# A change to a kernel

A Trainium2 kernel in raw Bass. Each change is traced through the code before it is run; then its result is given, and at the end why.

## The inputs

The reference program's inputs, by name, type and shape:

~~~text
x: float32 [8, 512, 256]
cond_1024: float32 [8, 256]
mask_BxS_bk1: bool [8, 512]
L0_cond_Wq: float32 [256, 256]
L0_cond_bq: float32 [256]
L0_cond_Wk: float32 [256, 256]
L0_cond_bk: float32 [256]
L0_cond_Wv: float32 [256, 256]
L0_cond_bv: float32 [256]
L0_cond_Wo: float32 [256, 256]
L0_cond_bo: float32 [256]
L0_cond_Wln1: float32 [256, 512]
L0_cond_bln1: float32 [512]
L0_cond_Wln2: float32 [256, 512]
L0_cond_bln2: float32 [512]
L0_cond_W1: float32 [256, 1024]
L0_cond_b1: float32 [1024]
L0_cond_W2: float32 [1024, 256]
L0_cond_b2: float32 [256]
L1_cond_W_mod: float32 [256, 1536]
L1_cond_b_mod: float32 [1536]
L1_cond_W_qkv: float32 [256, 3072]
L1_cond_W_out: float32 [1024, 256]
L1_cond_b_out: float32 [256]
L1_cond_W1: float32 [256, 1024]
L1_cond_b1: float32 [1024]
L1_cond_W2: float32 [1024, 256]
L1_cond_b2: float32 [256]
L2_cond_qkv_w: float32 [768, 256]
L2_cond_qkv_b: float32 [768]
L2_cond_proj_w: float32 [256, 256]
L2_cond_proj_b: float32 [256]
L2_cond_fc1_w: float32 [1024, 256]
L2_cond_fc1_b: float32 [1024]
L2_cond_fc2_w: float32 [256, 1024]
L2_cond_fc2_b: float32 [256]
L2_cond_ada_w: float32 [1536, 256]
L2_cond_ada_b: float32 [1536]
L3_cond_norm1_w: float32 [256]
L3_cond_norm1_b: float32 [256]
L3_cond_norm2_w: float32 [256]
L3_cond_norm2_b: float32 [256]
L3_cond_adaln1_W: float32 [256, 768]
L3_cond_adaln1_b: float32 [768]
L3_cond_adaln2_W: float32 [256, 768]
L3_cond_adaln2_b: float32 [768]
L3_cond_in_proj_W: float32 [256, 1024]
L3_cond_conv_w: float32 [512, 1, 4]
L3_cond_conv_b: float32 [512]
L3_cond_x_proj_W: float32 [512, 80]
L3_cond_dt_proj_W: float32 [16, 512]
L3_cond_dt_proj_b: float32 [512]
L3_cond_A_log: float32 [512, 32]
L3_cond_Dp: float32 [512]
L3_cond_out_proj_W: float32 [512, 256]
L3_cond_w1: float32 [256, 384]
L3_cond_w2: float32 [256, 384]
L3_cond_w3: float32 [384, 256]
~~~

## The kernel

This version passes the check below. Parts that the changes do not touch are left out, as marked.

~~~python
import concourse.bass as bass
from concourse import mybir
import math
from contextlib import ExitStack
from dataclasses import dataclass
FP32 = mybir.dt.float32
FP32R = mybir.dt.float32r
BF16 = mybir.dt.bfloat16
U8 = mybir.dt.uint8
ALU = mybir.AluOpType
ACT = mybir.ActivationFunctionType
AX = mybir.AxisListType
P = 128
B, T, D = 8, 512, 256
KEPT = 2
# ... lines 16 to 18 left out
GH = 4
# ... lines 20 to 25 left out
HD = 16
# ... lines 27 to 29 left out
DI = 2 * D
IC = DI // P
NS = 32
DTR = D // 16
NJ = 2
HB = P // NJ
DTL = NS
# ... lines 37 to 41 left out
class Semaphores:
# ... lines 43 to 47 left out
        self.each, self.batch = dict(each), 0
        self.lacking = dict(lacking)
    def __getitem__(self, name):
        return self.of[name]
# ... lines 52 to 58 stand in the diff
        self.region = {name: n for n, (_, _, names) in enumerate(regions) for name in names.split()}
        self.next = [start for start, _, _ in regions]
        self.end = [end for _, end, _ in regions]
    def __call__(self, name, shape, dt):
# ... lines 63 to 66 left out
        assert self.next[n] <= self.end[n], (self.tag, name, self.next[n], self.end[n])
# ... lines 68 to 71 left out
class First:
    S: object
    load: object
# ... lines 75 to 77 left out
    scaled: object
# ... lines 79 to 81 left out
    scale: int
# ... lines 83 to 110 left out
    def modulate(self, nc, act, c, of):
# ... lines 112 to 114 left out
        nc.scalar.activation(self.hT[:, c, :], of, ACT.Identity, bias=self.cur[:, self.shift + c:self.shift + c + 1],
                             scale=self.cur[:, self.scale + c:self.scale + c + 1]).then_inc(self.S["hT"], 1)
# ... lines 117 to 123 left out
class Norm:
    def __init__(self, sb, S, ident, half, eps):
        self.S, self.ident, self.half, self.eps = S, ident, half, eps
# ... lines 127 to 135 left out
        S = self.S
# ... lines 137 to 141 left out
    def scaled(self, nc, dve, x, n):
        S = self.S
        dve.wait_ge(*S.at("rstd", n + 1))
        if n or S.batch:
            dve.wait_ge(*S.at("hT_filled", DC * n))
        for t in range(TT):
            nc.vector.tensor_scalar(self.xn[:, t, :], x[:, t, :], self.mv[:, n, t, 0:1], self.rs[:, n, t:t + 1],
                                    ALU.subtract, ALU.mult).then_inc(S["xn"], 1)
    def gpsimd(self, nc, pool, n):
        S = self.S
# ... lines 152 to 157 left out
        S = self.S
# ... lines 159 to 164 left out
    def scalar(self, nc, act, n, banks, hT, cur, scale, shift):
        S = self.S
        for c in range(DC):
            act.wait_ge(*S.at("hT_filled", DC * n + c + 1))
            nc.scalar.activation(hT[:, c, :], banks[c], ACT.Identity, bias=cur[:, shift + c:shift + c + 1],
                                 scale=cur[:, scale + c:scale + c + 1]).then_inc(S["hT"], 1)
class NormAhead:
    def __init__(self, norm, consts, sb, hT, mod0, n_mod, scale, shift):
        self.norm, self.x, self.mod, self.hT = norm, consts["x"], consts["mod"], hT
        self.mod0, self.n_mod, self.scale, self.shift = mod0, n_mod, scale, shift
# ... lines 175 to 180 left out
    def scaled(self, nc, dve, b, n):
        self.norm.scaled(nc, dve, self.of(b), n)
# ... lines 183 to 191 left out
    def first(self, nc, banks):
# ... lines 193 to 208 left out
        self.S, self.mod, self.columns = S, mod, columns
        self.rows = sb("gate_rows", [P, len(columns), D], FP32)
        self.dram = nc.dram_tensor(f"{tag}_gates_dram", (B, len(columns), D), FP32, kind="Internal").ap()
# ... lines 212 to 223 left out
def residual(nc, dve, S, banks, bias, gate, tmp, x_b, n, filled):
    steps = (bias is not None) + (gate is not None) + 1
# ... lines 226 to 237 left out
    dve.wait_ge(*S.at("res", 2 * steps * (n + 1)))
AHEAD_AT = 5
def mlp_tensor(nc, pe, S, banks, hT, w1, w2, g, norm, ahead=None):
# ... lines 241 to 255 left out
    for t in range(TT):
# ... lines 257 to 259 left out
        if t % 2:
            last.then_inc(S["down_filled"], 1)
# ... lines 262 to 267 left out
class Modulation:
    FIRST, REST = range(0, MOD1), range(MOD1, MODS)
    def __init__(self, nc, consts, io, sb, banks):
# ... lines 271 to 280 left out
        sem = nc.alloc_semaphore
# ... lines 282 to 372 left out
def narrow_attention_layer(nc, consts, io, tag, mod0, eps, masked, spill, pool_of, regions):
# ... lines 374 to 398 left out
    if True:
        sb = Arena(nc, tag, regions)
# ... lines 401 to 424 left out
        scratch = nc.dram_tensor(f"{tag}_parts_dram", (DC, 2, P, SPLIT, T), BF16, kind="Internal").ap()
# ... lines 426 to 431 left out
        S = Semaphores(pool_of, LN_SEMS + [
            "load", "ones", "ones_in", "late", "cur", "gate_out", "gate_rows", "qk_filled", "v_filled", "qk", "part1", "rest", "part2",
            "part3", "v", "parts_out0", "parts_out1", "parts_out2", "parts_out3", "stacks0", "stacks1", "valid_in",
            "mask_in", "max_filled", "max_taken", "max_high", "max_low", "max_turned", "max_rows", "st_filled",
            "exp", "av", "oT", "turned", "rec", "normed", "oT_norm", "y_filled", "res", "up_filled", "gelu",
            "down_filled", "mlp_out", "mlp_res"], {
# ... lines 438 to 451 left out
        LOADS, LATE = 6, 5 + 2 * GH
        def load(sp):
            for to, of in ((wq, "wq"), (wk, "wk"), (wv, "wv")):
                sp.dma_start(to[:, :, :], io[tag + of].rearrange("(c p) n -> p c n", p=P)).then_inc(S["load"], 16)
            sp.dma_start(bqk[:, 0:DC], io[tag + "bq"]).then_inc(S["load"], 16)
            sp.dma_start(bqk[:, DC:2 * DC], io[tag + "bk"]).then_inc(S["load"], 16)
            sp.dma_start(bv[:, :], io[tag + "bv"].unsqueeze(0).broadcast_to([P, D])).then_inc(S["load"], 16)
        def late_sync(sp):
            for to, of in ((w1, "w1"), (w2, "w2")):
                sp.dma_start(to[:, :, :], io[tag + of].rearrange("(c p) n -> p c n", p=P)).then_inc(S["late"], 16)
            for to, of in ((bo, "bo"), (b2, "b2")):
                sp.dma_start(to[:, :], io[tag + of].unsqueeze(0).broadcast_to([P, D])).then_inc(S["late"], 16)
            sp.dma_start(b1[:, :], io[tag + "b1"]).then_inc(S["late"], 16)
# ... lines 465 to 467 left out
            for j in range(GH):
                for k in range(2):
                    row = (2 * j + k) * HD
                    sp.dma_start(wo[row:row + HD, :, :], wo_v[j, k]).then_inc(S["late"], 16)
        def valid_sync(sp, b):
            if masked:
                sp.dma_start(pm[:, :], io["valid"][bass.ds(b, 1), :].broadcast_to([P, T])).then_inc(S["valid_in"], 16)
# ... lines 475 to 602 left out
        def first_tensor_project(pe):
            pe.wait_ge(*S.at("load", 16 * LOADS))
# ... lines 605 to 621 left out
        def first_vector_stats(dve):
            dve.wait_ge(*S.at("load", 16 * LOADS))
# ... lines 624 to 658 left out
        first = First(
# ... lines 660 to 861 left out
        def scalar_batch(act, b, F):
# ... lines 863 to 866 left out
            for n in range(0, TILES, 2):
# ... lines 868 to 870 left out
                nc.scalar.activation(probs[:, n % SLOTS:n % SLOTS + 2, :], pair(n), ACT.Exp,
                                     scale=float(HD) ** -0.5).then_inc(S["exp"], 1)
# ... lines 873 to 905 left out
            if more:
                for k in range(2):
                    act.wait_ge(*S.at("down_filled", k + 1))
# ... lines 909 to 912 left out
        def tensor_batch(pe, b, F):
# ... lines 914 to 959 left out
            if b == 0:
                pe.wait_ge(*S.at("late", 16 * LATE))
# ... lines 962 to 1008 left out
            for t in range(TT):
                for j in range(MC):
# ... lines 1011 to 1013 left out
                    if t % 2 and j == MC - 1:
                        last.then_inc(S["down_filled"], 1)
# ... lines 1016 to 1056 left out
def wide_attention_layer(nc, consts, io, tag, mod0, eps, pool_of, regions):
# ... lines 1058 to 1060 left out
    PAIRS = H // 2
    UNITS = PAIRS * TT
# ... lines 1063 to 1066 left out
    LEAD_PAIRS = 2
# ... lines 1068 to 1073 left out
    if True:
        sb = Arena(nc, tag, regions)
# ... lines 1076 to 1092 left out
        S = Semaphores(pool_of, LN_SEMS + [
            "load", "late", "cur", "gate_out", "gate_rows", "proj_filled", "proj", "st_filled", "neg_max", "exp", "rec",
            "normed", "tr_filled0", "tr_filled1", "probs_T0", "probs_T1", "av", "oT", "y_filled", "res", "up_filled",
            "gelu", "down_filled"], {
            "cur_ahead": 1, "stats": 2 * TT, "aggr": 2 * TT, "var_eps": 2, "rstd": 2, "xn": 2 * TT, "hT_filled": 2 * DC,
            "hT": 2 * DC, "cur": 1, "gate_rows": 16, "proj_filled": PROJ, "proj": PROJ,
# ... lines 1099 to 1106 left out
        QK, TR, PV, PROJ_BANK = 0, 4, 6, 7
        UP_BANKS = (2, 3, 4, 5)
        def load(sp):
            for to, of in ((wq, "wq"), (wk, "wk"), (wv, "wv")):
                sp.dma_start(to[:, :, :], io[tag + of].rearrange("(c p) n -> p c n", p=P)).then_inc(S["load"], 16)
        def late_sync(sp):
            for to, of in ((wo, "wo"), (w1, "w1"), (w2, "w2")):
                sp.dma_start(to[:, :, :], io[tag + of].rearrange("(c p) n -> p c n", p=P)).then_inc(S["late"], 16)
            for to, of in ((bo, "bo"), (b2, "b2")):
                sp.dma_start(to[:, :], io[tag + of].unsqueeze(0).broadcast_to([P, D])).then_inc(S["late"], 16)
            sp.dma_start(b1[:, :], io[tag + "b1"]).then_inc(S["late"], 16)
        def project(pair, which, to):
# ... lines 1119 to 1123 left out
            else:
                both = slice(pair // 2 * 2 * P, (pair // 2 + 1) * 2 * P)
# ... lines 1126 to 1147 left out
        def take_max(u):
            both = psum[:, QK + 2 * (u % 2):QK + 2 * (u % 2) + 2, :]
# ... lines 1150 to 1163 left out
        def first_tensor_project(pe):
            pe.wait_ge(*S.at("load", 16 * 3))
# ... lines 1166 to 1193 left out
        first = First(
# ... lines 1195 to 1199 left out
        pair_of = lambda m: (m // 3 + LEAD_PAIRS) % PAIRS
# ... lines 1201 to 1284 left out
        def scalar_batch(act, b, F):
# ... lines 1286 to 1295 left out
            for u in range(UNITS):
# ... lines 1297 to 1309 left out
                if u in AHEAD_AT_UNIT and more:
# ... lines 1311 to 1313 left out
                    nc.scalar.activation(hT[:, c, :], bank[PROJ_BANK], ACT.Identity,
                                         bias=ahead.cur[:, shift1 + c:shift1 + c + 1],
                                         scale=ahead.cur[:, scale1 + c:scale1 + c + 1]).then_inc(S["hT"], 1)
# ... lines 1317 to 1342 left out
        def tensor_batch(pe, b, F):
# ... lines 1344 to 1405 left out
            for u in range(0, UNITS, 2):
                both = (u, u + 1)
# ... lines 1408 to 1424 left out
            if b == 0:
                pe.wait_ge(*S.at("late", 16 * 6))
# ... lines 1427 to 1448 left out
            if more:
                pe.wait_ge(*S.at("proj", PROJ - 2))
                project(pair_of(PROJ - 1), (PROJ - 1) % 3, proj_bank(PROJ - 1))
# ... lines 1452 to 1476 left out
            for t in range(TT):
                for j in range(MC):
# ... lines 1479 to 1481 left out
                    if t % 2 and j == MC - 1:
                        last.then_inc(S["down_filled"], 1)
# ... lines 1484 to 1518 left out
        return first, body
def mamba_layer(nc, consts, io, tag, mod0, eps, spilled, store, store_half, pool_of, regions):
    ident, ones, mod, x = consts["ident"], consts["ones"], consts["mod"], consts["x"]
    shift1, scale1, gate1, shift2, scale2, gate2 = (k * DC for k in range(6))
    n_mod = 6 * DC
    PAD = TAPS - 1
# ... lines 1525 to 1535 stand in the diff
    pool_scaled = lambda groups: sum(pool_ops(k) for k in range(2, min(groups + 1, 2 * GROUPS))) \
        + (pool_ops(0) + pool_ops(1) if groups == UNITS // IC else 0)
# ... lines 1538 to 1544 stand in the diff
    ROWS = DTL + 2 * NS
    dt_rows = (slice(0, DTL), slice(2 * NS, 2 * NS + DTL))
    c_rows = (slice(DTL, DTL + NS), slice(0, NS))
    b_rows = (slice(DTL + NS, DTL + 2 * NS), slice(NS, 2 * NS))
# ... lines 1549 to 1556 stand in the diff
        xpw = sb("xproj", [P, IC, DTL + ROWS], FP32)
        dtw = sb("dtw", [ROWS, DI], FP32)
        wout = sb("wout", [P, IC, D], FP32)
        w1, w2 = sb("w1", [P, DC, HID], FP32), sb("w2", [P, DC, HID], FP32)
# ... lines 1561 to 1563 left out
        a_neg = sb("a_neg", [P, GROUPS, IC, 2], FP32)
# ... lines 1565 to 1568 left out
        dtx_T = sb("dtx_T", [P, 2, TT, DI], FP32)
        b_T = sb("b_T", [P, 2, TT, NS], FP32)
        dt_rep = sb("dt_rep", [P, 2, IC, 2, T], FP32)
        mid_st, mid_mv = sb("mid_stats", [P, TT, 6], FP32), sb("mid_mean_var", [P, TT, 2], FP32)
        mid_ve, mid_rs, mid_bias = (sb(n, [P, TT], FP32) for n in ("mid_var_eps", "mid_rstd", "mid_bias"))
        S = Semaphores(pool_of, LN_SEMS + [
            "zeroed", "load", "load_a", "a_neg", "gather", "late", "cur", "gate_out", "gate_rows", "pads", "in_filled", "in_taken", "tap0", "taps", "xs",
            "dc_filled", "dc", "bT_filled", "bT", "c_out", "dt_filled", "dt", "y_first", "y_init", "dtx",
            "dtxT_filled", "dtxT_fwd", "dtxT_back", "zero", "c_rep", "dtxB", "dtxB_pool", "dtxB_vec", "decay", "bx_filled", "scan",
            "hc", "hc_last", "norm_bias", "mlp_add", "y_sum", "y_added", "gated", "y_filled", "res", "up_filled", "tanh", "silu", "prod",
            "down_filled"], {
            "cur_ahead": 1, "stats": 2 * TT, "aggr": 2 * TT, "var_eps": 2, "rstd": 2, "xn": 2 * TT, "hT_filled": 2 * DC,
# ... lines 1581 to 1588 stand in the diff
        s_spill, s_out, x_dram = spilled
        s_dt_rep = [nc.alloc_semaphore(f"{tag}_dt_rep{c}") for c in range(IC)]
        PER_CHUNK = 16 * 2 * NJ
        dt_rep_of = lambda b: PER_CHUNK * (b + 1)
        s_dt_back = nc.alloc_semaphore(f"{tag}_dt_back")
# ... lines 1594 to 1604 left out
        c_dram = nc.dram_tensor(f"{tag}_c_dram", (2, NS, T), FP32, kind="Internal").ap()
# ... lines 1606 to 1608 left out
        dc = sb("dt_and_c", [ROWS, 2, T], FP32)
        gates = Gates(nc, tag, sb, S, mod, [mod0 + gate1, mod0 + gate2])
        tmp = sb("res_tmp", [P, 2, 2, D], FP32)
        x_slot = lambda b: x[:, b % KEPT, :, :]
        hT_mlp = x[:, KEPT + 3, :, :].rearrange("p (c u) d -> p c (u d)", c=DC)
        mlp_tmp = x[:, KEPT + 3, :, :].rearrange("p (k u) d -> p k u d", k=2)
        hid = x[:, KEPT + 4:KEPT + 6, :, :].rearrange("p b t d -> p (b t d)")[:, 0:HC * T].rearrange("p (j t) -> p j t", t=T)
        xp = sb("x_padded", [P, IC, T + 2 * PAD], FP32)
# ... lines 1617 to 1623 stand in the diff
        hc_rest = sb("hc", [P, HCS - 3, 2, T], FP32)
        def hc_of(i):
            n = i % HCS
            if n >= 3:
                return hc_rest[:, n - 3, :, :]
            return x[:, KEPT + n, :, :].rearrange("p (s u) d -> p s (u d)", s=2)
        def zero_gpsimd(pool):
            nc.gpsimd.memset(xpw[:, :, :], 0.0).then_inc(S["zeroed"], 1)
            nc.gpsimd.memset(dtw[:, :], 0.0).then_inc(S["zeroed"], 1)
        def load(sp):
            sp.dma_start(win[:, :, :], io[tag + "win"].rearrange("(c p) n -> p c n", p=P)).then_inc(S["load"], 16)
            sp.dma_start(cw[:, :, :], io[tag + "conv_w"].rearrange("(c p) k -> p c k", p=P)).then_inc(S["load"], 16)
            sp.dma_start(cb[:, :], io[tag + "conv_b"]).then_inc(S["load"], 16)
            xpv = io[tag + "xp"].rearrange("(c p) n -> p c n", p=P)
            sp.wait_ge(*S.at("zeroed", 2))
            sp.dma_start(xpw[:, :, c_rows[0]], xpv[:, :, DTR + NS:DTR + 2 * NS]).then_inc(S["load"], 16)
            sp.dma_start(xpw[:, :, b_rows[0]], xpv[:, :, DTR:DTR + NS]).then_inc(S["load"], 16)
            for w, col in ((0, 0), (1, ROWS)):
                sp.dma_start(xpw[:, :, col:col + DTR], xpv[:, :, 0:DTR]).then_inc(S["load"], 16)
                sp.dma_start(dtw[dt_rows[w].start:dt_rows[w].start + DTR, :], io[tag + "dtw"]).then_inc(S["load"], 16)
        LOADS = 9
        def late_sync(sp):
            for to, of in ((wout, "wout"), (w1, "w1"), (w2, "w2"), (w3, "w3")):
                sp.dma_start(to[:, :, :], io[tag + of].rearrange("(c p) n -> p c n", p=P)).then_inc(S["late"], 16)
# ... lines 1648 to 1650 left out
        def negative_a(act):
            act.wait_ge(*S.at("load_a", 48))
            nc.scalar.activation(a_neg[:, :, :, :], a_neg[:, :, :, :], ACT.Exp).then_inc(S["a_neg"], 1)
            act.wait_ge(*S.at("a_neg", 1))
            nc.scalar.activation(a_neg[:, :, :, :], a_neg[:, :, :, :], ACT.Copy, scale=-1.0).then_inc(S["a_neg"], 1)
# ... lines 1656 to 1663 stand in the diff
                nc.scalar.activation(dtx_B[:, (k + 1) % 2, t, :, j, :],
                                     dtx_T[:, w, t, :].rearrange("p (b d) -> p b d", d=HB), ACT.Copy,
                                     scale=b_T[:, w, t, NJ * g + j:NJ * g + j + 1]).then_inc(S["dtxB"], 1)
        def scale_last(k, ops):
            w, g, _ = split(k * IC)
            for op in ops:
                t, j = op // NJ, op % NJ
                nc.gpsimd.tensor_scalar(dtx_B[:, (k + 1) % 2, t, :, j, :],
                                        dtx_T[:, w, t, :].rearrange("p (b d) -> p b d", d=HB),
                                        b_T[:, w, t, NJ * g + j:NJ * g + j + 1], 1.0,
                                        ALU.mult, ALU.mult).then_inc(S["dtxB_pool"], 1)
        def scale_first(dve):
            w, g, _ = split(0)
            for op in range(VEC_OPS):
                t, j = op // NJ, op % NJ
                nc.vector.tensor_scalar(dtx_B[:, 1, t, :, j, :], dtx_T[:, w, t, :].rearrange("p (b d) -> p b d", d=HB),
                                        b_T[:, w, t, NJ * g + j:NJ * g + j + 1], None,
                                        ALU.mult).then_inc(S["dtxB_vec"], 1)
# ... lines 1682 to 1689 stand in the diff
            k, c = i // IC, i % IC
            for s in range(2):
                for t in range(TT):
# ... lines 1693 to 1695 left out
            last.then_inc(S["bx_filled"], 1)
        def between_sync(sp):
# ... lines 1698 to 1700 left out
            for c in range(IC):
                sp.wait_ge(*S.at("dt", c + 1))
                for s in range(2):
                    for j in range(NJ):
                        sp.dma_start(dt_rep[half(j), 0, c, s, :], dt_all[half(s), c, 0, :]).then_inc(s_dt_rep[c], 16)
            sp.wait_ge(*S.at("c_out", 32))
        def back_sync(sp):
            for c in range(IC):
                for s in range(2):
                    for j in range(NJ):
                        sp.dma_start(dt_rep[half(j), 1, c, s, :], dt_all[half(s), c, 1, :]).then_inc(s_dt_back, 16)
# ... lines 1712 to 1726 left out
        def tail_vector(dve, x_end):
# ... lines 1728 to 1752 left out
            residual(nc, dve, S, bank[0:2], None, gates.rows[:, 1, :], mlp_tmp, x_end, 1, "down_filled")
        def tail_scalar(act):
# ... lines 1755 to 1757 left out
            def take_rows(k):
                for c in range(DC):
                    act.wait_ge(*S.at("hT_filled", DC * k + c + 1))
                    nc.scalar.activation(hT_mlp[:, c, cols(k)], bank[c][:, cols(k)], ACT.Identity,
                                         bias=cur[:, shift2 + c:shift2 + c + 1],
                                         scale=cur[:, scale2 + c:scale2 + c + 1]).then_inc(S["hT"], 1)
# ... lines 1764 to 1774 left out
        def tail_tensor(pe):
# ... lines 1776 to 1801 left out
            for k in range(2):
# ... lines 1803 to 1808 left out
                last.then_inc(S["down_filled"], 1)
        def between_gpsimd(pool, end, begin):
# ... lines 1811 to 1813 left out
            if begin and end:
                pool.wait_ge(*S.at("scan", UNITS))
                pads(pool)
            if end:
                norm.gpsimd(nc, pool, 1 if begin else 0)
            if begin:
                pool.wait_ge(*S.at("taps", 2 * (TAPS - 1) * IC))
# ... lines 1821 to 1828 stand in the diff
            dve.wait_ge(*S.at("pads", 2))
            for c in chunks:
                for j in range(1, TAPS):
# ... lines 1832 to 1839 left out
        def between_vector(dve, x_end, nxt, gate):
            end, begin = x_end is not None, nxt < B
            if begin and end:
# ... lines 1843 to 1848 left out
            elif end:
# ... lines 1850 to 1858 left out
            def take_back(c):
                dve.wait_ge(*S.at("dtxT_filled", 2 * c + 2))
                nc.vector.tensor_copy(dtx_T[:, 1, :, c * P:(c + 1) * P],
                                      dtxT_bank(c, 1).rearrange("p (t d) -> p t d", t=TT)).then_inc(S["dtxT_back"], 1)
# ... lines 1863 to 1867 left out
            if end:
# ... lines 1869 to 1874 left out
            if end:
                norm.scaled(nc, dve, x_end, 1)
            y_init(2)
            y_init(3)
            if end:
# ... lines 1880 to 1895 left out
            dve.wait_ge(*S.at("dtxT_fwd", IC))
# ... lines 1897 to 1904 left out
        def take_x(act, banks, scanned=False):
            act.wait_ge(*S.at("pads", 2))
            for c in range(IC):
# ... lines 1908 to 1913 left out
                for w in range(2):
                    src = xp[:, c, 0:T] if w == 0 else xp[:, c, T + 2 * PAD - 1:2 * PAD - 1:-1]
                    nc.scalar.activation(xs[:, c, w, :], src, ACT.Identity, bias=cb[:, c:c + 1],
                                         scale=cw[:, c, 0:1]).then_inc(S["tap0"], 1)
        def between_scalar(act, end, begin, nxt):
            if begin and end:
# ... lines 1920 to 1922 left out
            elif end:
# ... lines 1924 to 1928 left out
            def y_first(c):
                act.wait_ge(*S.at("xs", 2 * (c + 1)))
                if end:
                    act.wait_ge(*S.at("gated", c + 1))
                nc.scalar.activation(y[:, c, :], xs[:, c, 0, :], ACT.Copy,
                                     scale=dp[:, c:c + 1]).then_inc(S["y_first"], 1)
# ... lines 1935 to 1942 left out
            def take_forward(c):
                act.wait_ge(*S.at("dtxT_filled", 2 * c + 1))
                nc.scalar.activation(dtx_T[:, 0, :, c * P:(c + 1) * P],
                                     dtxT_bank(c, 0).rearrange("p (t d) -> p t d", t=TT),
                                     ACT.Copy).then_inc(S["dtxT_fwd"], 1)
# ... lines 1948 to 1959 left out
            for w in range(2):
                act.wait_ge(*S.at("dc_filled", w + 1))
                nc.scalar.activation(dc[:, w, :], bank[DC_BANKS[w]][0:ROWS, :], ACT.Copy).then_inc(S["dc"], 1)
# ... lines 1963 to 1966 left out
            if not end:
                negative_a(act)
            first_decay(act, 0, nxt)
            take_forward(2)
            take_forward(3)
# ... lines 1972 to 1977 stand in the diff
                first_decay(act, i, nxt)
            if end:
                tanh_up(act, 0, 0)
        def tanh_up(act, j, behind):
            act.wait_ge(*S.at("up_filled", j + 1 - behind))
            nc.scalar.activation(hid[:, j, :], bank[UP_BANKS[j][0]], ACT.Tanh, scale=0.5).then_inc(S["tanh"], 1)
        def first_decay(act, i, b):
            act.wait_ge(s_dt_rep[split(i)[2]], dt_rep_of(b))
# ... lines 1986 to 1993 left out
        def between_tensor(pe, end, begin):
            if end:
# ... lines 1996 to 2002 left out
                        last.then_inc(S["y_filled"], 1)
            if not begin:
                tail_tensor(pe)
# ... lines 2006 to 2011 stand in the diff
                    if c == IC - 1:
                        last.then_inc(S["dc_filled"], 1)
            def project_dt(c):
# ... lines 2015 to 2017 left out
                if c == 2 and end:
# ... lines 2019 to 2021 left out
                for w in range(2):
                    last = nc.tensor.matmul(dt_banks(c)[:, w, :], dtw[dt_rows[w], c * P:(c + 1) * P],
                                            dc[dt_rows[w], w, :], start=True, stop=True)
                last.then_inc(S["dt_filled"], 1)
            def fill_dtx_T(c):
# ... lines 2027 to 2029 left out
                else:
                    pe.wait_ge(*S.at("dtxT_fwd", c - 1))
                    pe.wait_ge(*S.at("dtxT_back", c - 1))
                for w in range(2):
# ... lines 2034 to 2036 left out
                    last.then_inc(S["dtxT_filled"], 1)
            def first_fill(i):
                pe.wait_ge(*S.at("dtxB", scaled(UNITS // IC) if end else OPS - pool_ops(0) - VEC_OPS))
                pe.wait_ge(*S.at("dtxB_pool", pool_scaled(UNITS // IC) - pool_ops(1) if end else pool_ops(0)))
                pe.wait_ge(*S.at("dtxB_vec", VEC_OPS))
# ... lines 2042 to 2047 left out
            if end:
# ... lines 2049 to 2061 left out
            if end:
# ... lines 2063 to 2065 left out
            if end:
                up_half(pe, 0, 1).then_inc(S["up_filled"], 1)
            fill_dtx_T(3)
            if end:
                pe.wait_ge(*S.at("dtxT_fwd", IC))
                pe.wait_ge(*S.at("dtxT_back", IC))
                up_half(pe, 1, 0)
            first_fill(0)
            pe.wait_ge(*S.at("dtxT_fwd", IC))
            pe.wait_ge(*S.at("dtxT_back", IC))
            first_fill(1)
            if end:
# ... lines 2078 to 2086 left out
        def mlp_step(pe, i):
# ... lines 2088 to 2097 left out
            if i == 5:
# ... lines 2099 to 2102 left out
                last.then_inc(S["down_filled"], 1)
                down(pe, 2, 2)
            if i == 6:
                for j in range(HC):
                    last = down(pe, 3, j)
                last.then_inc(S["down_filled"], 1)
        FIRST_BANKS = (7, 6, 0, 1)
        def first_sync(sp):
# ... lines 2111 to 2116 stand in the diff
            pe.wait_ge(*S.at("hT", DC))
            for m in range(IC):
                project_in(pe, m, FIRST_BANKS)
        def first_vector_end(dve):
# ... lines 2121 to 2125 left out
        first = First(
            S=S, load=load, sync=first_sync, rstd=lambda pool: norm.gpsimd(nc, pool, 0),
            stats=lambda dve: ahead.stats(nc, dve, 0, 0), scaled=lambda dve: ahead.scaled(nc, dve, 0, 0),
            xn=norm.xn, hT=hT, cur=ahead.cur, scale=scale1, shift=shift1,
# ... lines 2130 to 2135 left out
        def sync_batch(sp, b):
            begin, x_of_b = about(b)
            if S.batch:
                sp.wait_ge(*S.at("dtxT_filled", 0))
            for k in range(UNITS // IC):
# ... lines 2141 to 2148 left out
                w, g, _ = split(k * IC)
                if k >= CS:
                    sp.wait_ge(*S.at("hc", IC * (k - CS + 1)))
                for j in range(NJ):
                    sp.dma_start(c_rep[half(j), k % CS, :],
                                 c_dram[w, NJ * g + j, :].unsqueeze(0).broadcast_to([HB, T]))\
                        .then_inc(S["c_rep"], 16)
                if k == 0:
                    back_sync(sp)
                if k == CS - 1 and b == 0:
                    late_sync(sp)
# ... lines 2160 to 2165 stand in the diff
                    sp.wait_ge(*S.at("res", 2 * RES_STEPS + RES_STEPS * (k + 1)))
                    store_half(sp, b, k)
        def gpsimd_batch(pool, b):
            begin, x_of_b = about(b)
            for i in range(UNITS - 1):
                k = i // IC + 1
                if i % IC == 0 and 2 <= k < UNITS // IC:
                    pool.wait_ge(*S.at("bx_filled", IC * (k - 1) - FILLED))
                    scale_last(k, (OPS - pool_ops(k),))
                if i % IC == 1 and 2 <= k < UNITS // IC and pool_ops(k) == 2:
                    scale_last(k, (OPS - 1,))
                if i % IC == 0:
                    pool.wait_ge(*S.at("c_rep", 16 * NJ * (i // IC + 1)))
# ... lines 2179 to 2181 left out
                    pool.wait_ge(s_dt_back, dt_back_of(b))
                if i in ADD_AT and S.batch:
                    k = ADD_AT.index(i)
                    x_half = x_slot(b - 1)[:, 2 * k:2 * k + 2, :]
# ... lines 2186 to 2191 stand in the diff
                    pool.wait_ge(*S.at("y_sum", i - HCS + 1))
                pool.wait_ge(*S.at("scan", i + 1))
                nc.gpsimd.tensor_tensor(hc_of(i), h[:, i % HS, :, :], c_of(i),
# ... lines 2195 to 2213 left out
            between_gpsimd(pool, True, begin)
        def vector_batch(dve, b):
            begin, x_of_b = about(b)
# ... lines 2217 to 2230 stand in the diff
                nc.vector.tensor_tensor(sz[:, c, :], y_psum[:, c, :], sz[:, c, :], ALU.mult).then_inc(S["gated"], 1)
            for i in range(UNITS):
                scan_unit(i)
                w, g, c = split(i)
                if i in PRODUCTS_AFTER and S.batch:
                    mlp_products(dve, PRODUCTS_AFTER.index(i), HC)
                if i in RESIDUAL_AFTER and S.batch:
                    k = RESIDUAL_AFTER.index(i)
                    dve.wait_ge(*S.at("down_filled", k - 1))
# ... lines 2240 to 2242 left out
                if i == STATS_AFTER and begin:
                    if b + 1 >= KEPT:
                        dve.wait_ge(s_x_in, 16 * (b + 2 - KEPT))
# ... lines 2246 to 2250 left out
                if i == UNITS - 1:
                    dve.wait_ge(*S.at("scan", UNITS))
                    dve.wait_ge(*S.at("c_rep", 16 * NJ * (UNITS // IC)))
                    dve.wait_ge(*S.at("y_sum", UNITS - HCS))
                    nc.vector.tensor_tensor(hc_of(i), h[:, i % HS, :, :], c_of(i),
                                            ALU.mult).then_inc(S["hc_last"], 1)
            between_vector(dve, x_of_b, b + 1, gate)
        def scalar_batch(act, b):
            begin, x_of_b = about(b)
            def scales(q):
                k, c = q // IC, q % IC
                if c == 0 and k >= 2:
# ... lines 2263 to 2287 stand in the diff
            between_scalar(act, True, begin, b + 1)
        def tensor_batch(pe, b):
            begin, x_of_b = about(b)
            def fill(i):
                k, c = i // IC, i % IC
                if c == 0 and k:
                    pe.wait_ge(*S.at("dtxB", scaled(k)))
                    pe.wait_ge(*S.at("dtxB_pool", pool_scaled(k)))
                if i >= 2:
                    pe.wait_ge(*S.at("scan", i - 1))
                fill_bx(i)
            def y_sum(i):
                w, g, c = split(i)
# ... lines 2301 to 2306 left out
                for s in range(2):
                    row = hc_of(i)[:, s, :] if w == 0 else hc_of(i)[:, s, ::-1]
                    last = nc.tensor.matmul(y_psum[half(s), c, :], gather[:, :], row,
                                            start=(w == 0 and g == 0), stop=(w == 1 and g == GROUPS - 1))
# ... lines 2311 to 2316 left out
            for i in range(UNITS):
                if FILLED <= i + 1 < UNITS:
# ... lines 2319 to 2323 left out
                if i == UNITS - 1 and begin:
                    pe.wait_ge(*S.at("scan", UNITS - 1))
# ... lines 2326 to 2337 left out
            if begin:
                pe.wait_ge(*S.at("scan", UNITS))
                project_in(pe, 2)
                project_in(pe, 3)
            if b == 0:
                pe.wait_ge(*S.at("late", 16 * 4))
# ... lines 2344 to 2374 left out
_INPUTS = {
# ... lines 2376 to 2398 left out
    "l3_win": lambda a: a["L3_cond_in_proj_W"], "l3_conv_w": lambda a: a["L3_cond_conv_w"].reshape(DI, TAPS),
# ... lines 2400 to 2407 left out
def _by_group(a_log):
    a = a_log.reshape(IC, 2, HB, NS // NJ, NJ)
    return a.transpose(4, 2, 3, 0, 1).reshape(P, NS // NJ * IC * 2)
# ... lines 2411 to 2415 left out
REGIONS0 = [(BASE, 186528, "wq wk wv wo w1 w2 bqk bv bo b2 b1 cur qk parts q_stack k_stack v_and_ones row_max max_rows probs oT "
                        "max_cols rec o_by_query o_normed"),
            (186528, END, "g res_tmp ln_stats ln_mean_var ln_var_eps ln_rstd ln_xn hT hT_mlp cur_ahead")]
# ... lines 2419 to 2442 left out
REGIONS3 = [
    (51744, 81440, "silu_z y w1 w2 w3 wout"),
    (81440, 81536, "conv_w conv_b"),
    (81536, 93824, "win xproj dtw"),
    (93824, 126592, "dt_rep"),
# ... lines 2448 to 2453 stand in the diff
    (180128, 196512, "dt"),
    (196544, 229312, "dtx_B"),
    (196544, 212928, "res_tmp"),
# ... lines 2457 to 2460 left out
def program(nc, io, out):
    for name, dt, rows in (("valid", FP32, B), ("valid16", BF16, B), ("bar16", BF16, B), ("ones16", BF16, 1)):
        io[name] = nc.dram_tensor(f"{name}_dram", (rows, T), dt, kind="Internal").ap()
    with ExitStack() as ctx:
        sb = lambda n, s, d: ctx.enter_context(nc.sbuf_tensor(n, s, d))
# ... lines 2466 to 2470 left out
        consts["psum"] = ctx.enter_context(nc.psum_tensor("psum", [P, 8, T], FP32))
        s_spill, s_out = nc.alloc_semaphore("spill"), nc.alloc_semaphore("out")
        x_dram = nc.dram_tensor("x_dram", (B, P, TT, D), FP32, kind="Internal").ap()
# ... lines 2474 to 2478 left out
        def store(sp, b):
            sp.dma_start(out[b].rearrange("(t p) d -> p t d", p=P), consts["x"][:, b % KEPT, :, :]).then_inc(s_out, 16)
        def store_half(sp, b, k):
            sp.dma_start(out[b].rearrange("(t p) d -> p t d", p=P)[:, 2 * k:2 * k + 2, :],
                         consts["x"][:, b % KEPT, 2 * k:2 * k + 2, :]).then_inc(s_out, 16)
# ... lines 2484 to 2494 left out
def kernel(**inputs):
# ... lines 2496 to 2501 left out
    for name, lay in _INPUTS.items():
        a = np.ascontiguousarray(lay(given))
        arrays[f"in_{name}"] = a
        io[name] = nc.dram_tensor(f"in_{name}", a.shape, mybir.dt.from_np(a.dtype), kind="ExternalInput").ap()
    out = nc.dram_tensor("out_x", (B, T, D), FP32, kind="ExternalOutput").ap()
# ... lines 2507 to 2509 left out
~~~

## The check

Each version is built for the chip and then run in the instruction-level simulator with its race detector on. The run must end, and the outputs must be finite and agree with the reference within bounds. A version can fail by a data race, a semaphore race, a deadlock, NaN or inf, wrong values, a read of memory that it has not written, or a refusal by the build. The simulator fills memory that was never written with NaN and refuses most reads of bytes that still belong to an earlier tile.

## Change 1, to the kernel above

~~~diff
--- before.py
+++ after.py
@@ -52,7 +52,7 @@
     def at(self, name, n):
         lacking = self.lacking.get(name, 0) if self.batch == B - 1 else 0
         return self.of[name], self.batch * self.each.get(name, 0) - lacking + n
-BASE, END = 51744, 229344
+X_BASE, BASE, END = 16512, 51744, 229344
 class Arena:
     def __init__(self, nc, tag, regions):
         self.nc, self.tag = nc, tag
@@ -1525,11 +1525,16 @@
     GROUPS = NS // NJ
     UNITS = 2 * GROUPS * IC
     OPS = TT * NJ
-    DECAYS, HS, HCS, CS = 3, 3, 7, 4
+    HS, HCS, CS = 3, 7, 4
     PAIRS_AHEAD = 6
+    CYCLE = 2 * IC
+    PAIRED = 2
+    SINGLE = PAIRED * CYCLE
+    DECAYS_AT = {-3: ((0, 0), (0, 1)), -2: ((1, 0),), -1: ((1, 1), (2, 0)), 0: ((2, 1),), 1: ((3, 0),), 2: ((3, 1),)}
+    SCALES_AT = {0: (0, 1), 1: (2, 3), 2: (4, 5, 6), 3: (0, 1, 2), 4: (3, 4, 5, 6)}
     RES_STEPS = 2
     ADDED_AT = tuple(range(4 * IC, 8 * IC, IC))
-    pool_ops = lambda k: {0: 2, 1: 4}.get(k, 1 + k % 2)
+    pool_ops = lambda k: {0: 2, 1: 4}.get(k, 1)
     VEC_OPS = 3
     scaled = lambda groups: sum(OPS - pool_ops(k % (2 * GROUPS)) for k in range(1, groups + 1)) \
         - (VEC_OPS if groups == UNITS // IC else 0)
@@ -1538,7 +1543,9 @@
     PRODUCTS_AFTER, RESIDUAL_AFTER, ADD_AT, STORE_AT, ROWS_FIRST_AT = (0, 1, 4), (6, 7), (8, 9), 3, 10
     BEHIND, CATCH_UP = 7, 80
     FILLED = 2
-    DECAYED = DECAYS - 1
+    DECAYED = 2
+    decayed = lambda i: 2 * (i + 1) if i < SINGLE else 2 * SINGLE + 2 * IC * (i // CYCLE - PAIRED) + 2 * (i % IC + 1)
+    ZEROED, ZEROED_LATE = 2, 1
     STATS_AFTER, BIAS_AFTER, COLUMNS_AFTER, SCALED_AFTER = UNITS // 2, UNITS // 2 + 4, UNITS - 4, UNITS - 4
     CUR_AFTER = UNITS // 4
     SKEW = 2
@@ -1549,8 +1556,7 @@
     x_cols = (slice(0, ROWS), slice(DTL, DTL + ROWS))
     half = lambda k: slice(HB * k, HB * (k + 1))
     def split(i):
-        w, g, c = i // (GROUPS * IC), i // IC % GROUPS, i % IC
-        return w, g, c
+        return i // IC % 2, i // (2 * IC), i % IC
     if True:
         sb = Arena(nc, tag, regions)
         win = sb("win", [P, DC, 2 * DI], FP32)
@@ -1581,8 +1587,8 @@
             "hT": 2 * DC, "cur": 1, "gate_rows": 16, "pads": 2, "in_filled": 2 * IC,
             "in_taken": 2 * IC, "tap0": 2 * IC, "taps": 2 * (TAPS - 1) * IC, "xs": 2 * IC, "dc_filled": 2, "dc": 2,
             "bT_filled": 1, "bT": 1, "c_out": 32, "dt_filled": IC, "dt": IC, "y_first": IC, "y_init": IC, "dtx": IC,
-            "dtxT_filled": 2 * IC, "dtxT_fwd": IC, "dtxT_back": IC, "dtxB_vec": VEC_OPS, "zero": 1, "c_rep": 16 * NJ * UNITS // IC,
-            "dtxB": scaled(UNITS // IC), "dtxB_pool": pool_scaled(UNITS // IC), "decay": 2 * UNITS, "bx_filled": UNITS,
+            "dtxT_filled": 2 * IC, "dtxT_fwd": IC, "dtxT_back": IC, "dtxB_vec": VEC_OPS, "zero": ZEROED + ZEROED_LATE, "c_rep": 16 * NJ * UNITS // IC,
+            "dtxB": scaled(UNITS // IC), "dtxB_pool": pool_scaled(UNITS // IC), "decay": decayed(UNITS - 1), "bx_filled": UNITS,
             "scan": UNITS, "hc": UNITS - 1, "hc_last": 1, "norm_bias": 2, "y_sum": UNITS, "y_added": IC, "gated": IC, "y_filled": 2,
             "res": 2 * RES_STEPS + 2, "mlp_add": 2, "up_filled": HC, "tanh": HC, "silu": HC, "prod": HC, "down_filled": 2})
         s_x_in = nc.alloc_semaphore(f"{tag}_x_in")
@@ -1617,7 +1623,28 @@
         xs = sb("xs", [P, IC, 2, T], FP32)
         dt_all = sb("dt", [P, IC, 2, T], FP32)
         dtx_B = sb("dtx_B", [P, 2, TT, IC * 2, NJ, HB], FP32)
-        decay = sb("decay", [P, DECAYS, 2, T], FP32)
+        decay = sb("decay", [P, IC - 1, 2, T], FP32)
+        room = sb("room", [P, (END - X_BASE) // 4], FP32)
+        at = lambda address: (address - X_BASE) // 4
+        SLOT = 2 * T
+        W_AT = at(89728)
+        x_at = lambda n: (KEPT + n) * SLOT
+        fwd_slots = (x_at(4), x_at(3), W_AT, x_at(4))
+        back_slots = tuple(at(147136) + n * SLOT for n in range(IC - 1)) + (x_at(5),)
+        single_slots = back_slots[0:IC - 1] + (W_AT,)
+        lent = room[:, W_AT:W_AT + SLOT]
+        xpw_dram = nc.dram_tensor(f"{tag}_xpw_dram", (P, IC, DTL + ROWS), FP32, kind="Internal").ap()
+        dtw_dram = nc.dram_tensor(f"{tag}_dtw_dram", (ROWS, DI), FP32, kind="Internal").ap()
+        s_saved, s_back_in = nc.alloc_semaphore(f"{tag}_saved"), nc.alloc_semaphore(f"{tag}_back_in")
+        def slot_of(i):
+            w, g, c = split(i)
+            return single_slots[c] if i < SINGLE else (fwd_slots, back_slots)[w][c]
+        def decay_of(i):
+            return room[:, slot_of(i):slot_of(i) + SLOT]
+        def pair_of(c, s):
+            low, high = sorted((fwd_slots[c], back_slots[c]))
+            both = bass.AP(room[:, :].tensor, low + s * T + 1, [[(END - X_BASE) // 4, P], [high - low, 2], [1, T - 1]])
+            return both, low == fwd_slots[c]
         c_rep = sb("c_rep", [P, CS, T], FP32)
         h_buf = sb("h", [P, HS * 2 * T + SKEW], FP32)
         h = h_buf[:, SKEW:].rearrange("p (r s t) -> p r s t", r=HS, s=2)
@@ -1656,8 +1683,10 @@
             act.wait_ge(*S.at("a_neg", 2))
         def scale_pair(q):
             k, c = q // IC, q % IC
+            scale_ops(k, (2 * c, 2 * c + 1))
+        def scale_ops(k, ops):
             w, g, _ = split(k * IC)
-            for op in (2 * c, 2 * c + 1):
+            for op in ops:
                 if op >= OPS - pool_ops(k) or k == 0 and op < VEC_OPS:
                     continue
                 t, j = op // NJ, op % NJ
@@ -1682,8 +1711,12 @@
         def decay_unit(i):
             w, g, c = split(i)
             for s in range(2):
-                nc.scalar.activation(decay[:, i % DECAYS, s, 1:T], dt_rep[:, w, c, s, 1:T], ACT.Exp,
+                nc.scalar.activation(decay_of(i)[:, s * T + 1:(s + 1) * T], dt_rep[:, w, c, s, 1:T], ACT.Exp,
                                      scale=a_neg[:, g, c, s:s + 1]).then_inc(S["decay"], 1)
+        def decay_pair(g, c, s):
+            both, forward_first = pair_of(c, s)
+            steps = dt_rep[:, :, c, s, 1:T] if forward_first else dt_rep[:, ::-1, c, s, 1:T]
+            nc.scalar.activation(both, steps, ACT.Exp, scale=a_neg[:, g, c, s:s + 1]).then_inc(S["decay"], 1)
         def c_of(i):
             return c_rep[:, i // IC % CS, :].unsqueeze(1).broadcast_to([P, 2, T])
         def fill_bx(i):
@@ -1821,8 +1854,12 @@
                 nc.gpsimd.memset(decay[:, :, :, 0:1], 0.0).then_inc(S["zero"], 1)
                 pool.wait_ge(*S.at("bT", 1))
                 pool.wait_ge(*S.at("dtxT_fwd", IC))
+                pool.wait_ge(*S.at("dtxT_back", IC))
                 pool.wait_ge(*S.at("hT", (2 if end else 1) * DC))
                 pool.wait_ge(*S.at("c_out", 32))
+                if not end:
+                    pool.wait_ge(s_saved, 32)
+                nc.gpsimd.memset(lent.rearrange("p (s t) -> p s t", s=2)[:, :, 0:1], 0.0).then_inc(S["zero"], 1)
                 scale_last(0, range(OPS - pool_ops(0), OPS))
                 scale_last(1, range(OPS - pool_ops(1), OPS))
         def convolve(dve, chunks=range(IC)):
@@ -1972,6 +2009,7 @@
             act.wait_ge(*S.at("c_out", 32))
             act.wait_ge(*S.at("bT", 1))
             act.wait_ge(*S.at("dtxT_fwd", IC))
+            act.wait_ge(*S.at("dtxT_back", IC))
             for q in range(IC):
                 scale_pair(q)
             for i in range(1, DECAYED):
@@ -2006,6 +2044,8 @@
                 return
             def project_x(c):
                 pe.wait_ge(*S.at("xs", 2 * (c + 1)))
+                if end and c == 0:
+                    pe.wait_ge(s_back_in, 32 * (S.batch + 1))
                 for w in range(2):
                     last = nc.tensor.matmul(bank[DC_BANKS[w]][0:ROWS, :], xpw[:, c, x_cols[w]], xs[:, c, w, :],
                                             start=(c == 0), stop=(c == IC - 1))
@@ -2111,6 +2151,9 @@
             sp.dma_start(dtb[:, :], io[tag + "dtb"]).then_inc(S["load_a"], 16)
             sp.dma_start(dp[:, :], io[tag + "dp"]).then_inc(S["load_a"], 16)
             sp.dma_start(a_neg[:, :, :, :].rearrange("p g c s -> p (g c s)"), io[tag + "alog"]).then_inc(S["load_a"], 16)
+            sp.wait_ge(*S.at("load", 16 * LOADS))
+            sp.dma_start(xpw_dram, xpw[:, :, :]).then_inc(s_saved, 16)
+            sp.dma_start(dtw_dram, dtw[:, :]).then_inc(s_saved, 16)
             between_sync(sp)
         def first_tensor_project(pe):
             pe.wait_ge(*S.at("load", 16 * LOADS))
@@ -2160,6 +2203,9 @@
                     gates.columns_out(sp)
                 sp.wait_ge(*S.at("c_rep", 16 * NJ * (k + 1)))
             if begin:
+                sp.wait_ge(*S.at("scan", UNITS - IC - 1))
+                sp.dma_start(xpw[:, :, :], xpw_dram).then_inc(s_back_in, 16)
+                sp.dma_start(dtw[:, :], dtw_dram).then_inc(s_back_in, 16)
                 between_sync(sp)
             else:
                 for k in range(2):
@@ -2186,6 +2232,11 @@
                     pool.wait_ge(*S.at("res", k - 1))
                     nc.gpsimd.tensor_tensor(x_half, x_half, mlp_tmp[:, k, :, :], ALU.add).then_inc(S["mlp_add"], 1)
                     pool.wait_ge(*S.at("mlp_add", k - 1))
+                if i == ADD_AT[-1] + 1:
+                    if S.batch:
+                        pool.wait_ge(*S.at("down_filled", 0))
+                    nc.gpsimd.memset(x[:, KEPT + 3:KEPT + 6, :, :].rearrange("p b (s u) d -> p b s (u d)", s=2)[:, :, :, 0:1],
+                                     0.0).then_inc(S["zero"], 1)
                 if i == 0 and b == 0:
                     pool.wait_ge(s_spill, 16 * (B - KEPT))
                 if i >= HCS:
@@ -2217,14 +2268,16 @@
             def scan_unit(i):
                 if i == 0 and S.batch:
                     dve.wait_ge(*S.at("zero", 0))
+                if i == SINGLE:
+                    dve.wait_ge(*S.at("zero", ZEROED_LATE))
                 if i >= FILLED or S.batch:
                     dve.wait_ge(*S.at("bx_filled", i + 1 - FILLED))
                 if i >= DECAYED or S.batch:
-                    dve.wait_ge(*S.at("decay", 2 * (i + 1 - DECAYED)))
+                    dve.wait_ge(*S.at("decay", decayed(i) - 2 * DECAYED))
                 if i >= HS:
                     dve.wait_ge(*S.at("hc", i - HS + 1))
                 both = lambda part: part.rearrange("p s t -> p (s t)")
-                nc.vector.tensor_tensor_scan(both(h[:, i % HS, :, :]), both(decay[:, i % DECAYS, :, :]),
+                nc.vector.tensor_tensor_scan(both(h[:, i % HS, :, :]), decay_of(i),
                                              both(bx_psum(i)), 0.0, ALU.mult, ALU.add).then_inc(S["scan"], 1)
             def gate(c):
                 dve.wait_ge(*S.at("y_sum", UNITS - IC + c + 1))
@@ -2263,25 +2316,43 @@
                     act.wait_ge(*S.at("bx_filled", IC * (k - 1) - FILLED))
                 scale_pair(q)
             def decays(i):
-                if i >= DECAYS:
-                    act.wait_ge(*S.at("scan", i - DECAYS + 1))
+                if i >= IC:
+                    act.wait_ge(*S.at("scan", i - IC + 1))
                 if i < IC:
                     act.wait_ge(s_dt_rep[i], dt_rep_of(b))
-                if i == UNITS // 2:
+                if i == IC:
                     act.wait_ge(s_dt_back, dt_back_of(b))
                 decay_unit(i)
+            def pairs(g, r):
+                for c, s in DECAYS_AT.get(r, ()):
+                    if g == PAIRED and c == 0:
+                        act.wait_ge(*S.at("zero", ZEROED_LATE))
+                    late = c == IC - 1 or g == PAIRED and c == IC - 2
+                    act.wait_ge(*S.at("scan", CYCLE * g + c - (2 if late else IC - 1)))
+                    decay_pair(g, c, s)
+            def scales_by_cycle(g, r):
+                k = 2 * g + 1 if r < 3 else 2 * g + 2
+                if r in SCALES_AT and 2 * PAIRED <= k < UNITS // IC:
+                    if SCALES_AT[r][0] == 0:
+                        act.wait_ge(*S.at("bx_filled", IC * (k - 1) - FILLED))
+                    scale_ops(k, SCALES_AT[r])
             for q in range(IC, PAIRS_AHEAD):
                 scales(q)
             for i in range(UNITS):
                 if i in PRODUCTS_AFTER[1:] and S.batch:
                     tanh_up(act, PRODUCTS_AFTER.index(i), HC)
-                if i + DECAYED < UNITS:
+                if i + DECAYED < SINGLE:
                     decays(i + DECAYED)
-                if i + PAIRS_AHEAD < UNITS:
+                if i + PAIRS_AHEAD < SINGLE:
                     scales(i + PAIRS_AHEAD)
+                g, r = (i + 3) // CYCLE, (i + 3) % CYCLE - 3
+                if PAIRED <= g < GROUPS:
+                    pairs(g, r)
+                scales_by_cycle(g, r)
                 if i == SCALED_AFTER and begin:
                     act.wait_ge(*S.at("norm_bias", 2))
                     act.wait_ge(*S.at("bx_filled", UNITS - IC - FILLED))
+                    act.wait_ge(*S.at("scan", UNITS - CYCLE + 1))
                     for t in range(TT):
                         nc.scalar.activation(norm.xn[:, t, :], x_slot(b + 1)[:, t, :], ACT.Identity,
                                              bias=mid_bias[:, t:t + 1], scale=mid_rs[:, t:t + 1]).then_inc(S["xn"], 1)
@@ -2448,6 +2519,7 @@
     (126592, 147104, "c_rep h"),
     (126592, 142976, "xs"),
     (147136, 159424, "decay"),
+    (X_BASE, END, "room"),
     (147136, 159424, "x_padded"),
     (159424, 180128, "dtx_T b_T gate_rows a_neg gather dtb dp cur mid_stats mid_mean_var mid_var_eps mid_rstd mid_bias"),
     (180128, 196512, "hc"),
~~~

### Trace

1. Hunks in order.
- `X_BASE` = 16512 is added.
- Constants: `DECAYS` goes; `CYCLE` = 8, `PAIRED` = 2, `SINGLE` = 16, tables `DECAYS_AT` and `SCALES_AT`; `pool_ops` is 1 for k ≥ 2.
- `DECAYED` stays 2; `decayed(i)`, `ZEROED` = 2 and `ZEROED_LATE` = 1 are new.
- `split` alternates direction every IC = 4 units.
- Per-batch counts: "zero" 3, "decay" `decayed(UNITS - 1)`.
- New tensor `room` over [16512, 229344), slot tables, `lent`, two DRAM tensors, semaphores `s_saved` and `s_back_in`, hand-built AP `pair_of`.
- `scale_ops` is split out of `scale_pair`.
- `decay_unit` writes through `room`; `decay_pair` is new.
- `between_gpsimd`: two waits and a memset of `lent`.
- `between_scalar`: wait on "dtxT_back".
- `project_x`: wait on `s_back_in`.
- `first_sync` saves `xpw` and `dtw` to DRAM.
- `sync_batch` restores them after a "scan" wait.
- `gpsimd_batch`: memset of column 0 in three `x` slots at i = 10.
- `scan_unit`: new waits, reads `decay_of(i)`.
- `scalar_batch`: `decays`, `pairs`, `scales_by_cycle`, a "scan" wait before `norm.xn`.
- `REGIONS3` gains `room`.

2. Sizes. T = 512, D = 256, TT = 4, GROUPS = 16, UNITS = 128, OPS = 8, ROWS = 96. `room` has 212832/4 = 53208 floats and fills its region exactly. An `x` slot is 1024 floats = SLOT; 8 slots end at byte 49280, below BASE. That `x` starts at 16512 is not printed. Offsets: `x_at(3)` = 5120, `x_at(4)` = 6144, `x_at(5)` = 7168, `W_AT` = 18304, back slots 32656, 33680, 34704.

3. What `lent` covers. Bytes 89728 to 93824. `win` is 2·1024·4 = 8192 bytes, 81536 to 89728; `xpw` is 4·128·4 = 2048, to 91776; `dtw` is 2048, to 93824. So `lent` is exactly `xpw` plus `dtw`, with `win` untouched.

4. `pair_of` legality. Dim 0 steps one row, 53208. The later steps `high - low` are 26512, 28560, 16400 and 1024. The Trainium skill, "SBUF — State Buffer", states that dim 0 must step one row and that a step of 32768 fails code generation; all four are smaller and stay inside the row. For every c, `low == fwd_slots[c]`, so `dt_rep[:, :, c, s, 1:T]`, shape [128, 2, 511], matches and the reversed form never runs.

5. Counts. Decay: units 0 to 15 give 32, groups 2 to 15 give 8 each, 144 in all; `decayed(127)` = 32 + 8·13 + 8 = 144. `DECAYS_AT` issues (0,0) to (3,1) in order at i = 8g−3 to 8g+2, so `decayed(16)` = 34 covers both halves of c = 0, and `decayed(20)` = 34 serves the backward unit. The first `DECAYED` units come from the previous batch, hence the −4. Scales: `scales` covers k = 1 to 3; `scales_by_cycle` gives k = 2g+2 at r = 3, 4 and k = 2g+1 at r = 0 to 2. k = 4 comes at g = 1, k = 3 is excluded, k = 31 comes at g = 15 and k = 32 is excluded; 7 ops each equals `OPS - pool_ops(k)`. The counts agree.

6. Reuse waits in `pairs`. "scan" ≥ n means units 0 to n−1 are done.
- c = 0 waits 8g−3. Slot `x_at(4)` was read by forward c = 3, unit 8g−5; back slot 0 by unit 8g−4. Both are covered.
- c = 1 waits 8g−2 for unit 8g−3. c = 2 waits 8g−1 for unit 8g−2.
- At g = 2, c = 2 writes `W_AT`, read by single unit 15: `late` gives 16+2−2 = 16.
- c = 3 waits 8g+1: `x_at(4)` was just read by unit 8g, `x_at(5)` by unit 8g−1.
In `decays`, slot c is reused after 4 units and the wait is i−3. Each of these holds.

7. Cycles? `pairs` at i = 8g+1 needs scan of unit 8g, which needs decays from i = 8g−3 and fill with k = 2g scales, issued at i = 8g−5 and 8g−4. `scales_by_cycle` at i = 8g waits `bx_filled` for fill of unit 8g−1, which needs scan of unit 8g−3, whose decays came earlier. Scales for k = 2g+1 finish at i = 8g+2, before unit 8g+4 needs them. ACT at i = 13 waits on "zero" from Pool at i = 10, which needs no scan later than that of unit 9. No cycle shows in the printed lines.

8. "zero" values. Batch 0's opening raises 2 before the loop; each batch then adds the late memset and, but for the last, two in `between_gpsimd`. The wait at `zero, 0` for batch b ≥ 1 is 3b. The sequence, counting the opening, is 2, then late 3, then 4, 5 at the end of batch 0. If the opening counts from 0, `at("zero", 0)` in batch 1 is 3, which the late memset of batch 0 already meets, and `ZEROED_LATE` in batch 0 is 1, which the opening meets. In the passing code the same shape, each = 1 and wait `zero, 0`, would likewise be met by the opening alone. The `FILLED` and `DECAYED` offsets resolve this: `decayed(i) - 2 * DECAYED` at i = 2, batch 0, is 2, so the opening's 4 increments are not counted in `at`, and the value b·each counts only what the loop raised. How the opening is offset is left out. On that convention 3b and 3b+1 are the intended values.

9. Late memset. It writes column 0 of both halves in `x` slots KEPT+3 to KEPT+5, which hold `mlp_tmp`, `hT_mlp` and `hid`. `mlp_tmp` was last read by Pool's add at i = 9, followed by its own wait on "mlp_add". `hid` is read by the down matmuls, closed by `down_filled, 0` on the step-8 convention. In batch 0 these slots hold spilled inputs, and `pool.wait_ge(s_spill, ...)` at i = 0 precedes the memset. ACT's pair writes wait on "zero" at g = 2, c = 0.

10. End of batch. `x_at(5)` is last read by unit 127, `x_at(4)` by 123, `x_at(3)` by 121. `hT_mlp` is written after `y_filled`, which follows all scans through `y_sum` and `gated`. `xp` shares the `decay` bytes, and `pads` waits on "scan" UNITS. The added wait "scan" 121 before `norm.xn` suggests an alias with a slot read by unit 120, `x_at(4)`. That slot is written again at i = 121, 122 for c = 3 and read by unit 123, which would need 124. Where `norm.xn` lives is left out, so no fault is established; `dtx_B` half 1 is the alias the older `bx_filled` wait guards.

11. Save and restore. The save waits for all 9 loads. Pool's memset waits `s_saved` 32 in the opening, and on `c_out`, `dtxT_back` and `hT`, of which `dtxT_back` follows `project_x` and `project_dt`. The first ACT write to `W_AT` is unit 3, at i = 1, columns 1 onward. It follows PE's reads through "dtxT_back" IC. Against the save DMA's read in batch 0, `decays(3)` has no "scan" wait. A chain would run through Pool's `scale_last(0)` to `first_fill`, but ACT first waits on "scan" at `decays(4)`, i = 2, and `scales(6)` and `scales(7)` do not wait on `bx_filled` until q = 8. SP issues later DMAs without waiting on `s_saved`, and the Trainium skill, "DMA: Bandwidth & Descriptors", says completion is not FIFO per issuing engine. So in batch 0 ACT's write to `room[18304...]` has no printed order after the DMA reads of `xpw` and `dtw`; PE's path through `first_fill` does not come back to ACT before i = 1. The restore waits "scan" 123, covering unit 122, the last reader of `W_AT`; `project_x` waits 32(b+1), both DMAs.

12. Later batches. `tanh_up` at i = 1 and `decays(3)` write different bytes. The restored `xpw` is read by PE before `dtxT_back`, so ACT's write is ordered there.

13. Weighing. Counts, shapes and reuse waits close. The open access is `decay_unit(3)` in batch 0 writing `lent` while only Pool has waited on `s_saved`. Lines left out in `between_scalar` could tie ACT to Pool, but none printed does. The save DMAs are issued long before, so the values are probably right; an order-based detector would still flag the pair. The forecast is a data race on the `xpw`/`dtw` bytes.

Verdict before the run: it fails with a data race (chance of passing: 42 in 100).

### Result

The version read memory that it had not written, or went out of bounds.

~~~text
RuntimeError: Attempt to read data for sbuf tensor l3__room_190 (id: 152) accessed memory that's potentially conflicting with
  - l3__decay_189 (line 68, 
~~~

## Trying a fix

The message, cut after "line 68", says that a read through `l3__room_190` met bytes that still belong to `l3__decay_189`. `between_gpsimd` zeroes column 0 with `nc.gpsimd.memset(decay[:, :, :, 0:1], 0.0)`. `decay_unit` then writes only columns 1 to T-1, through `room`. The changed `scan_unit` reads whole slots through `decay_of(i)`, so it meets column 0 under the old name; unit 0 does so at `at(147136)` = 32656. The line that sets it off is that new operand. A repair has to write the zeros under the name that reads them. The late memset has the same slip: it zeroes column 0 of three slots through `x`, while paired units read them through `room`. That `x` starts at `X_BASE` is likely. `lent` is already a view of `room`.

~~~diff
--- before.py
+++ after.py
@@ -1852,5 +1852,7 @@
             if begin:
                 pool.wait_ge(*S.at("taps", 2 * (TAPS - 1) * IC))
-                nc.gpsimd.memset(decay[:, :, :, 0:1], 0.0).then_inc(S["zero"], 1)
+                nc.gpsimd.memset(room[:, back_slots[0]:back_slots[0] + (IC - 1) * SLOT]
+                                 .rearrange("p (n s t) -> p n s t", n=IC - 1, s=2)[:, :, :, 0:1],
+                                 0.0).then_inc(S["zero"], 1)
                 pool.wait_ge(*S.at("bT", 1))
                 pool.wait_ge(*S.at("dtxT_fwd", IC))
@@ -2236,5 +2238,5 @@
                     if S.batch:
                         pool.wait_ge(*S.at("down_filled", 0))
-                    nc.gpsimd.memset(x[:, KEPT + 3:KEPT + 6, :, :].rearrange("p b (s u) d -> p b s (u d)", s=2)[:, :, :, 0:1],
+                    nc.gpsimd.memset(room[:, x_at(3):x_at(6)].rearrange("p (n s t) -> p n s t", n=3, s=2)[:, :, :, 0:1],
                                      0.0).then_inc(S["zero"], 1)
                 if i == 0 and b == 0:
~~~

Both memsets keep their place, waits and increments, and cover the same columns: offsets 32656 to 35728 and 5120 to 8192, each three slots of two halves. Every element that a scan reads as decay is then last written through `room`. The first fault hid everything after the first scans, so an ordering fault around the lent bytes, the saved weights or the `x` slots may still show. The counts and reuse waits recounted in steps 5 and 6 hold, which favours a pass. Chance of passing: 77 in 100.

The patched version passed the check.

The pass confirms that giving the zeroed columns the name under which the scans read them ends the refusal; the patched version was not run on a chip. For the `decay` columns the same bytes get the same zeros in the same order, so the patch only quiets the check. It gives up no overlap and no part of the change. The late hunk rests on the guess that `x` starts at `X_BASE`, and no run tested it alone.

## Why change 1 failed

The rule comes from the message and the check's description: most reads under one tensor's name, this scan's among them, are refused where another tensor last wrote the bytes. In the original kernel the memset, the Exp and the scan all used `decay`, so the zeroed columns had one name from the memset to the scan. By the code's addresses only the checker objects to this read.

The trace in hindsight. No step asked under which name the start columns of `decay_of(i)` were written before the scan read them. Step 2 computed "back slots 32656, 33680, 34704" without noting that they lie on `(147136, 159424, "decay")`. Step 1 omitted the kept `decay = sb("decay", [P, IC - 1, 2, T], FP32)`. Step 9, "It writes column 0 of both halves in `x` slots", checked order and assumed that a write as `x` serves a read as `room`.

The forecast came from step 11, "no printed order after the DMA reads". The patched version leaves those lines as they were, with Pool alone in the printed lines waiting on `s_saved`, and it passed with no race reported. So step 13's "an order-based detector would still flag the pair" did not hold for this check. Step 11 also missed a printed order. Before `decay_unit(3)`, `decays` waits on `s_dt_rep[i]`, and SP issues those copies in `between_sync(sp)`, after the two saves. Within one ring a later packet's write comes after an earlier packet's read. By the rule in the Trainium skill, "DMA: Bandwidth & Descriptors", the saves with 128 and 96 rows and the copies with 64 rows each use all 16 engines, so the full count follows the reads of the saves on every engine. The step's remark that completion is not FIFO is true, but it does not remove this order of a read before a later write. The slot offsets of step 2 and the counts of step 5 hold.

To carry over. When a change redirects reads to a new tensor that overlays existing SBUF tensors, list every byte each read covers and check that its last write used the new name. Include columns that only an older, unchanged memset fills.
